# A change to a kernel

A Trainium2 kernel in raw Bass. Each change is traced through the code before it is run; then its result is given, and at the end why.

## The inputs

The reference program's inputs, by name, type and shape:

~~~text
L0_attn_x: float32 [8, 512, 128]
L0_attn_w_qkv: float32 [384, 128]
L0_attn_w_out: float32 [128, 128]
L0_ffn_ln1_g: float32 [128]
L0_ffn_ln1_b: float32 [128]
L0_ffn_ln2_g: float32 [128]
L0_ffn_ln2_b: float32 [128]
L0_ffn_w_qkv: float32 [128, 384]
L0_ffn_w_o: float32 [128, 128]
L0_ffn_w_gate: float32 [128, 8]
L0_ffn_w1: float32 [8, 128, 512]
L0_ffn_b1: float32 [8, 512]
L0_ffn_w2: float32 [8, 512, 128]
L0_ffn_b2: float32 [8, 128]
~~~

## The kernel

This version passes the check below. Parts that the changes do not touch are left out, as marked.

~~~python
from contextlib import ExitStack
import numpy as np
import concourse.bass as bass
from concourse import mybir
F32 = mybir.dt.float32
BF16 = mybir.dt.bfloat16
U32 = mybir.dt.uint32
I32 = mybir.dt.int32
ALU = mybir.AluOpType
ACT = mybir.ActivationFunctionType
AX_X = mybir.AxisListType.X
P = 128
B, T, C = 8, 512, 128
NT = T // P
# ... lines 15 to 19 left out
TOP = 2
NEG = -3e38
N = B * T
WEIGHT, PLACE = C, C + 1
ROW = C + 2
CHOICES = TOP * NT
BLK = P
BLOCKS = TOP * N // BLK + E - 1
EARLY = 6
EARLY_BLOCKS = TOP * EARLY * T // BLK - (E - 1)
# ... lines 30 to 34 left out
SETTLED = TOP * EARLY * T // BLK + E - 1
SEG = N + BLK
SEG_BLOCKS = N // BLK
SPARE = BLOCKS - TOP * N // BLK
TABLE_ROWS = E * SEG + SPARE * BLK
X_DEPTH = 12
# ... lines 41 to 44 left out
H_LAG, Y_LAG = 1, 3
PACK_W1, PACK_B1 = 0, F
FIRST = F + FT
PACK_W2, PACK_B2 = FIRST, FIRST + FT * C
PACK = PACK_B2 + C
W_QKV = (0, 4 * C)
W_OUT = (3 * C, 7 * C)
# ... lines 52 to 58 stand in the diff
TILES_R = 2
GS = H // TILES_R
STACK_K = 48
SCORE_K = 50
# ... lines 63 to 79 left out
def layer(u):
    return LOCAL if u < B else CAUSAL
def real(u):
    return 0 <= u < UNITS
PAIRS = {LOCAL: 14, CAUSAL: 20}
LEAD = {LOCAL: 3, CAUSAL: 5}
BEFORE = [sum(PAIRS[layer(v)] for v in range(u)) for u in range(UNITS + 1)]
PAIRS_ALL = BEFORE[UNITS]
ITERATIONS = range(-2, UNITS)
LAST = UNITS - 1
CHAIN = {"values": (0, 1), "copy": 1, "turn": 3, "on": 5, "out": 7, "moments": 8, "variances": 10, "root": 11, "apply": 12, "xf": 14,
         "logits": 16, "copy_rows": 17, "choose": 18, "gap": 20, "rank": 20, "place": 20, "weigh": 22, "plan": 24, "send": 24, "tails": 28}
SETTLED_SHARES = EARLY // 2
ADD_OUTPUTS = {SETTLED + 1 + 2 * share + 3 * choice: (share, choice) for choice in range(TOP) for share in range(SETTLED_SHARES)}
FIRST_FINAL = SETTLED + 13
BLOCK_MOMENTS = {FIRST_FINAL + n: (0, n) for n in range(4)}
BLOCK_VARIANCE = FIRST_FINAL + 4
# ... lines 97 to 102 stand in the diff
    return [n for n in range(m - Y_LAG + (m > CLOSE), last + 1) if 0 <= n < BLOCKS]
def steps(it):
    return 6 if it == -2 else PAIRS[layer(it)]
def score_pair(kind, k):
    if kind == LOCAL:
# ... lines 108 to 118 left out
def values_of(kind):
    if kind == LOCAL:
        return [(k,) for k in range(14)]
    return [tuple(5 * g + k for k in ks) for g in range(4) for ks in ((0, 1), (2, 3), (4,))]
VALUES = {kind: values_of(kind) for kind in (LOCAL, CAUSAL)}
# ... lines 124 to 126 left out
def value_step(kind, n):
    first = n % HALF_VALUES[kind] == 0
    return VALUES[kind][n][-1] + (3 if kind == LOCAL and first else 2)
VALUE_OF_PAIR = {kind: [next(n for n, pairs in enumerate(VALUES[kind]) if k in pairs) for k in range(PAIRS[kind])]
                 for kind in (LOCAL, CAUSAL)}
def values_at(it, k):
    out = []
    for u, step in ((it - 1, k + steps(it - 1) if it > -2 else 0), (it, k)):
        if real(u):
            out += [(u, n) for n in range(len(VALUES[layer(u)])) if value_step(layer(u), n) == step]
    return out
def maxima_table():
    table = {}
    for u in range(UNITS):
# ... lines 141 to 146 left out
        n = PAIRS[layer(u)]
        for i, slot in enumerate(slots):
            table.setdefault(slot, []).extend((u, m) for m in range(n * i // len(slots), n * (i + 1) // len(slots)))
    return table
MAXIMA = maxima_table()
# ... lines 152 to 171 stand in the diff
    return out
def turns_at(it, k):
    return real(it - 1) and k == TURN_STEP
JOB = {job: n + 1 for n, job in enumerate(job for it in range(-2, UNITS + 1) for k in range(steps(it)) for job in jobs_at(it, k))}
def ring_tables():
    order = []
    for it in ITERATIONS:
        for k in range(steps(it)):
            if real(it):
                order.append(("score", BEFORE[it] + k))
            order += [("max", BEFORE[u] + m) for u, m in MAXIMA.get((it, k), ())]
# ... lines 183 to 188 left out
def build(nc, x_t_in, x_in, w_in_all, pack_in, out):
    ctx = ExitStack()
    with ctx:
        def sb(name, shape, dt=F32):
            return ctx.enter_context(nc.sbuf_tensor(name, shape, dt))
        def sem(name):
            return ctx.enter_context(nc.semaphore(name))
        resid = sb("resid", [P, B, NT, C])
# ... lines 197 to 203 left out
        ident = sb("ident", [P, P])
# ... lines 205 to 216 left out
        h_in = sb("h_in", [P, NT, C])
# ... lines 218 to 226 left out
        o_norm = sb("o_norm", [P, NT, C])
        o_norm_t = sb("o_norm_t", [P, T])
        moe_in_t = sb("moe_in_t", [P, T])
        y = sb("y", [P, NT, C])
        stats = sb("stats", [P, NT, 6])
        mean_var = sb("mean_var", [P, NT, 2])
        var_eps = sb("var_eps", [P, 2, NT])
# ... lines 234 to 240 stand in the diff
        top_idf = sb("top_idf", [P, NT, TOP])
        gap = sb("gap", [P, NT])
        gap_exp = sb("gap_exp", [P, NT])
        gap_sum = sb("gap_sum", [P, NT])
        onehot = sb("onehot", [P, 2 * CHOICES + 1, E], BF16)
        chosen = onehot[:, CHOICES:2 * CHOICES, :]
        tri_b = sb("tri_b", [P, P], BF16)
        square_b = sb("square_b", [P, P], BF16)
# ... lines 249 to 255 stand in the diff
        blocks_of = sb("blocks_of", [P, E])
        end_block = sb("end_block", [P, E])
        skip_rows = sb("skip_rows", [P, E])
        next_less = sb("next_less", [P, E])
# ... lines 260 to 297 left out
        side_ps = ctx.enter_context(nc.psum_tensor("side_ps", [P, 2, T], F32))
        o_ps, misc = side_ps[:, 0, :], side_ps[:, 1, :]
        turn_ps, hidden_ps, y_ps = ([pair_ps[RING_AT["score", PAIRS_ALL - i][0]][:, half, :] for half in range(2)] for i in (3, 2, 1))
        scratch = nc.dram_tensor("parts_dram", (2, SLOTS, P, T), BF16, kind="Internal").ap()
        table = nc.dram_tensor("rows_dram", (TABLE_ROWS, ROW), F32, kind="Internal").ap()
        outputs = nc.dram_tensor("outputs_dram", (TOP * N, C), F32, kind="Internal").ap()
        ROUTE = ("vals", "idx", "idf", "eq0", "eq1", "sum", "w0")
        PLACING = ("at", "next", "own", "sum", "rows")
        PIECE_STATS = [(last - first) // 2 for first, last in PIECES]
        FINAL_BEFORE = [sum(n + 2 for n in PIECE_STATS[:i]) for i in range(len(PIECES) + 1)]
        first_weights, weights_in = sem("first_weights"), sem("weights_in")
        moe_w = sem("moe_w")
        ones_made = sem("ones_made")
        ones_in = sem("ones_in")
        masks_made, masks_cut = sem("masks_made"), sem("masks_cut")
        va_cleared, va_ready = sem("va_cleared"), sem("va_ready")
        ranks_made = sem("ranks_made")
        xt_in = [sem(f"xt_in{i}") for i in range(2)]
        tok_in = [sem(f"tok_in{i}") for i in range(2)]
        misc_filled, misc_taken = sem("misc_filled"), sem("misc_taken")
        h_ready = sem("h_ready")
        projected, high_ready, rest_ready = sem("projected"), sem("high_ready"), sem("rest_ready")
        middle_ready, low_ready = sem("middle_ready"), sem("low_ready")
        stored_high, stored_low = sem("stored_high"), sem("stored_low")
        stack_in = [sem(f"stack_in{i}") for i in range(STACKS)]
        max_filled, max_done, max_merged = sem("max_filled"), sem("max_done"), sem("max_merged")
        shift_hi, shift_lo = sem("shift_hi"), sem("shift_lo")
        shift_in = [sem(f"shift_in{i}") for i in range(STACKS)]
        score_filled, exp_done, masked = sem("score_filled"), sem("exp_done"), sem("masked")
        pv_done, o_copied = sem("pv_done"), sem("o_copied")
# ... lines 328 to 336 stand in the diff
        bx_in = [sem(f"bx_in{i}") for i in range(X_DEPTH)]
        bx_ps, bx_sb = sem("bx_ps"), sem("bx_sb")
        hidden_filled, hidden_ready = sem("hidden_filled"), sem("hidden_ready")
        block_ps, biased, block_done = sem("block_ps"), sem("biased"), sem("block_done")
        y_out = [sem(f"y_out{i}") for i in range(X_DEPTH)]
        y_in = [sem(f"y_in{i}") for i in range(len(PIECES))]
        halves_ready = sem("halves_ready")
        final_sums, final_done = sem("final_sums"), sem("final_done")
        final_root, final_shift = sem("final_root"), sem("final_shift")
        act_result, dve_result, result_out = sem("act_result"), sem("dve_result"), sem("result_out")
        by_choice = outputs.rearrange("(r p n) c -> r p n c", r=TOP, p=P)
# ... lines 348 to 350 left out
        def final(n, width):
            return final_sb[:, n * B * NT:(n + width) * B * NT].rearrange("p (t w) -> p t w", w=width)
# ... lines 353 to 369 left out
        def _(sp):
            sp.dma_start(weights[:, 0:2 * C], w_in_all[:, 0:2 * C]).then_inc(first_weights, 16)
            sp.dma_start(x_t[0][:, :], x_t_in[0]).then_inc(xt_in[0], 16)
            sp.dma_start(weights[:, 2 * C:W_ALL], w_in_all[:, 2 * C:W_ALL]).then_inc(weights_in, 16)
# ... lines 374 to 378 left out
            def load_x_t(u):
                sp.wait_ge(misc_filled, JOB["v", u - 2])
                sp.dma_start(x_t[u % 2][:, :], x_t_in[u]).then_inc(xt_in[u % 2], 16)
            def load_x_tok(u):
                if u >= 2:
                    sp.wait_ge(misc_taken, JOB["out", u - 2])
# ... lines 385 to 412 left out
            def load_shift(u):
                sp.wait_ge(misc_taken, JOB["shift", u])
# ... lines 415 to 417 left out
            for it in ITERATIONS:
# ... lines 419 to 423 left out
                if real(it + 3) and it + 3 >= 2 and layer(it + 3) == LOCAL:
                    load_x_t(it + 3)
                if real(it) and layer(it) == LOCAL:
                    load_x_tok(it)
                if real(it) and layer(it) == CAUSAL:
                    sp.dma_start(pack[:, it - B, :], pack_in[:, it - B, :]).then_inc(moe_w, 16)
                if it == B:
                    sp.wait_ge(null_ready, 2)
                    sp.dma_start(table[E * SEG:TABLE_ROWS, :].rearrange("(p r) c -> p r c", p=P),
                                 null_row[:, :].unsqueeze(1).to_broadcast([P, SPARE * BLK // P, ROW])).then_inc(spared, 16)
                if real(it + 1):
                    load_shift(it + 1)
            def null_tail(e):
                end = nc.values_load(segment_end[0:1, e:e + 1], engines=[mybir.EngineType.SP], min_val=e * SEG, max_val=e * SEG + N)
                sp.dma_start(table[bass.ds(end, BLK), :], null_row[:, :]).then_inc(tails_out, 16)
            def load_block(n):
# ... lines 440 to 442 left out
                if starts_group(n):
                    first_rows.update(words(block_row, n, group_end(n), mybir.EngineType.SP, TABLE_ROWS - BLK))
                sp.dma_start(block_x[i], table[bass.ds(first_rows[n], BLK), :]).then_inc(bx_in[i], 16)
            first_rows = {}
# ... lines 447 to 457 stand in the diff
                if CHAIN["tails"] <= n < CHAIN["tails"] + E:
                    if n == CHAIN["tails"]:
                        sp.wait_ge(ends_ready, 1)
                    null_tail(n - CHAIN["tails"])
# ... lines 462 to 465 left out
            for piece in range(len(PIECES)):
                if 1 <= piece <= len(HALVES):
                    sp.wait_ge(y_in[HALVES[piece - 1]], TOP * 16)
# ... lines 469 to 474 left out
        def _(pool):
# ... lines 476 to 509 left out
            def late_constants():
                nc.gpsimd.memset(null_row[:, 0:PLACE], 0.0).then_inc(null_ready, 1)
# ... lines 512 to 533 left out
            def mask(u, k):
# ... lines 535 to 537 left out
                if layer(u) == LOCAL:
# ... lines 539 to 555 left out
                    nc.gpsimd.affine_select(out=blocks[:, 0:8:2, :], in_=blocks[:, 0:8:2, :], compare_op=ALU.is_ge, fill=0.0, base=0,
                                            pattern=[[0, 4], [1, P]], channel_multiplier=-1).then_inc(masked, 1)
            def send(b, j):
                if j == 0:
# ... lines 560 to 568 stand in the diff
                    nc.gpsimd.tensor_tensor(rstd[:, :, :], var_eps[:, :, :], neg_half[:, :, :], ALU.pow).then_inc(rstd_done, 1)
                else:
                    nc.gpsimd.tensor_tensor(rstd[:, 0, :], var_eps[:, 0, :], neg_half[:, 0, :], ALU.pow).then_inc(rstd_done, 1)
            def add_residual(w):
                b = w - B
                pool.wait_ge(misc_taken, JOB["out", w])
                nc.gpsimd.dma_start(resid[:, b, :, :], y[:, :, :], accum_op=ALU.add).then_inc(sum_ready, 16)
            for it in ITERATIONS:
                w = it - 1
# ... lines 578 to 594 stand in the diff
                place = block_x[n % X_DEPTH][:, PLACE:ROW].bitcast(U32)
                nc.gpsimd.indirect_dma_start(out=outputs[:, :], out_offset=bass.IndirectOffsetOnAxis(ap=place, axis=0),
                                             in_=block_y[n % Y_DEPTH], in_offset=None, bounds_check=TOP * N - 1,
                                             oob_is_err=False).then_inc(y_out[n % X_DEPTH], 16)
            pool.wait_ge(pv_done, VALUES_ALL)
            nc.gpsimd.memset(halves, -0.5).then_inc(halves_ready, 1)
# ... lines 601 to 607 stand in the diff
                    pool.wait_ge(y_in[share], choice * 16)
                nc.gpsimd.dma_start(sum_tiles[:, tiles(share), :], by_choice[choice][:, tiles(share), :], accum_op=ALU.add
                                    ).then_inc(y_in[share], 16)
            def final_power(piece):
                pool.wait_ge(final_done, FINAL_BEFORE[piece + 1])
                nc.gpsimd.tensor_tensor(final_rstd[:, tiles(piece), :], final_var[:, tiles(piece), :], halves[:, tiles(piece), :],
                                        ALU.pow).then_inc(final_root, 1)
# ... lines 615 to 622 stand in the diff
                if n in ADD_OUTPUTS:
                    add_outputs(*ADD_OUTPUTS[n])
            for piece in range(len(PIECES)):
                final_power(piece)
        @block.scalar
        def _(act):
# ... lines 629 to 637 left out
            def copy_o(u, half):
# ... lines 639 to 641 left out
                nc.scalar.activation(o_t[:, half, :], o_ps[:, :], ACT.Copy).then_inc(o_copied, 1)
            def make_h(u):
                b = u - B
                act.wait_ge(x1_ready, b + 1)
                if b:
                    act.wait_ge(misc_filled, JOB["xt", u - 1])
# ... lines 648 to 650 left out
            def take_xt(u):
                act.wait_ge(misc_filled, JOB["xt", u])
                act.wait_ge(misc_filled, JOB["v", u - 2])
                nc.scalar.activation(x_t[u % 2][:, :], misc[:, :], ACT.Identity, scale=norms[:, 0:1], bias=norms[:, 1:2]
                                     ).then_inc(misc_taken, 1)
            def high_part(u):
# ... lines 657 to 659 left out
                for side in range(2):
                    act.wait_ge(projected, 2 * u + side + 1)
                    nc.scalar.activation(parts[:, 0, side, :], pair_ps[RING_AT["project", u][0]][:, side, :], ACT.Copy).then_inc(high_ready, 1)
            def middle_part(u):
                act.wait_ge(rest_ready, 2 * u + 2)
                nc.scalar.activation(parts[:, 1, :, :], rest[:, :, :], ACT.Copy).then_inc(middle_ready, 1)
            def take_v(u):
                act.wait_ge(misc_filled, JOB["v", u])
# ... lines 668 to 671 left out
                nc.scalar.activation(place, misc[:, :].rearrange("p (t h d) -> p t h d", t=NT, d=HD), ACT.Copy).then_inc(misc_taken, 1)
            def take_on(w):
                act.wait_ge(misc_filled, JOB["on", w])
                if w:
                    act.wait_ge(misc_filled, JOB["out", w - 1])
                nc.scalar.activation(o_norm_t[:, :], misc[:, :], ACT.Copy).then_inc(misc_taken, 1)
            def take_xf(w):
                act.wait_ge(misc_filled, JOB["xf", w])
                if w > B:
                    act.wait_ge(misc_filled, JOB["logits", w - 1])
                nc.scalar.activation(moe_in_t[:, :], misc[:, :], ACT.Identity, scale=norms[:, 2:3], bias=norms[:, 3:4]
                                     ).then_inc(misc_taken, 1)
# ... lines 684 to 692 stand in the diff
                    act.wait_ge(shift_in[(u - 1) % STACKS], ((u - 1) // STACKS + 1) * SHIFT_LOADS)
                nc.scalar.activation(shift_t[:, :], misc[0:4 * GS, :], ACT.Copy).then_inc(misc_taken, 1)
            def exp_gap(w):
                b = w - B
# ... lines 697 to 700 left out
            for it in ITERATIONS:
# ... lines 702 to 704 left out
                for k in range(steps(it)):
# ... lines 706 to 714 left out
                    if "on" in before:
                        take_on(before["on"])
                    if "xf" in before:
                        take_xf(before["xf"])
                    if real(it):
                        exponent(it, k)
                    if k == 2 and real(w):
                        copy_o(w, 1)
                    if real(it) and k == value_step(layer(it), HALF_VALUES[layer(it)] - 1) + 1:
# ... lines 724 to 732 stand in the diff
            def activate(n):
                act.wait_ge(hidden_filled, n + 1)
                if n >= H_DEPTH:
                    act.wait_ge(block_ps, n - H_DEPTH + 1)
# ... lines 737 to 740 left out
            for n in range(BLOCKS):
                m = n + H_LAG
                if m == CHAIN["on"]:
                    take_on(LAST)
                if m == CHAIN["xf"]:
                    take_xf(LAST)
                if m == CHAIN["copy_rows"]:
                    copy_rows(LAST)
                if m == CHAIN["gap"]:
                    exp_gap(LAST)
                activate(n)
                if m == CHAIN["copy"]:
                    copy_o(LAST, 1)
# ... lines 754 to 764 left out
        def _(dve):
# ... lines 766 to 789 left out
            def split_shift(u):
                tops = row_max[u % 2][:, 0:NT, :, :]
                dve.wait_ge(max_done, BEFORE[u + 1])
                if layer(u) == CAUSAL:
                    thirds = row_max[u % 2][:, NT:3 * NT + 1:NT, :, :]
                    nc.vector.tensor_reduce(tops[:, 2, :, :], thirds.rearrange("p n r g -> p r g n"), AX_X, ALU.max).then_inc(max_merged, 1)
                    dve.wait_ge(max_merged, u - B + 1)
                if u:
                    dve.wait_ge(misc_filled, JOB["shift", u - 1])
# ... lines 799 to 812 left out
            def divide(w):
                turned_ps = side_ps if w == LAST else pair_ps[RING_AT["turn", w][0]]
# ... lines 815 to 820 left out
                if w:
                    dve.wait_ge(misc_filled, JOB["on", w - 1])
                nc.vector.tensor_tensor(o_norm[:, :, :].rearrange("p t (h d) -> p (t h) d", d=HD), view[:, :, 0:HD],
                                        inv_sum[:, :].unsqueeze(2).to_broadcast([P, NT * H, HD]), ALU.mult).then_inc(divided, 1)
            def add_input(w):
                dve.wait_ge(misc_filled, JOB["out", w])
                proj = misc[:, :].rearrange("p (t c) -> p t c", c=C)
                if layer(w) == LOCAL:
                    dve.wait_ge(tok_in[w % 2], (w // 2 + 1) * 16)
                    if w:
                        dve.wait_ge(x1_ready, w)
                    nc.vector.tensor_tensor(y[:, :, :], proj, x_tok[w % 2][:, :, :], ALU.add).then_inc(misc_taken, 1)
                else:
                    b = w - B
# ... lines 835 to 841 stand in the diff
                for t in range(NT):
                    last = nc.vector.bn_stats(stats[:, t, :], y[:, t, :])
                last.then_inc(stats_done, 1)
                dve.wait_ge(stats_done, w + 1)
                for t in range(NT):
                    last = nc.vector.bn_aggr(mean_var[:, t, :], stats[:, t, :])
                last.then_inc(mean_done, 1)
            def variances(w):
                dve.wait_ge(mean_done, w + 1)
                if w:
                    dve.wait_ge(rstd_done, w)
# ... lines 853 to 858 stand in the diff
                    nc.vector.tensor_tensor(h_part[:, :], var_eps[:, 0, :], rstd[:, 0, :], ALU.mult).then_inc(h_part_done, 1)
                    for t in range(NT):
                        nc.vector.tensor_scalar(resid[:, w, t, :], y[:, t, :], mean_var[:, t, 0:1], rstd[:, 0, t:t + 1],
                                                ALU.subtract, ALU.mult)
                    dve.wait_ge(h_part_done, w + 1)
                    nc.vector.tensor_tensor(h_scale[:, w, :], h_part[:, :], rstd[:, 1, :], ALU.mult).then_inc(x1_ready, 1)
                else:
# ... lines 866 to 875 stand in the diff
                if w > B:
                    dve.wait_ge(routed, (w - B) * len(ROUTE))
                dve.wait_ge(misc_filled, JOB["logits", w])
                nc.vector.tensor_copy(logits[:, :, :].rearrange("p t e -> p (t e)"), misc[:, 0:NT * E]).then_inc(misc_taken, 1)
            def top_two(w):
                dve.wait_ge(misc_taken, JOB["logits", w])
                for t in range(NT):
                    last = nc.vector.max(top_val[:, t, :], logits[:, t, :])
                last.then_inc(routed, 1)
            def choose(w):
                b = w - B
# ... lines 887 to 890 left out
                for t in range(NT):
                    nc.vector.max_index(top_idx[:, t, :], top_val[:, t, :], logits[:, t, :])
                nc.vector.tensor_tensor(gap[:, :], top_val[:, :, 1], top_val[:, :, 0], ALU.subtract).then_inc(routed, 1)
                dve.wait_ge(routed, done["idx"])
                nc.vector.tensor_copy(top_idf[:, :, :], top_idx[:, :, 0:TOP]).then_inc(routed, 1)
                dve.wait_ge(routed, done["idf"])
                dve.wait_ge(ranks_made, 2)
                if b:
                    dve.wait_ge(misc_filled, JOB["rank", w - 1])
                    dve.wait_ge(placing, b * len(PLACING))
                for r in range(TOP):
                    nc.vector.tensor_tensor(chosen[:, r * NT:(r + 1) * NT, :], expert_ids[:, :, :],
                                            top_idf[:, :, r:r + 1].to_broadcast([P, NT, E]), ALU.is_equal).then_inc(routed, 1)
            def place(w):
                b = w - B
                done = {name: b * len(PLACING) + (i + 1) for i, name in enumerate(PLACING)}
                earlier = misc[:, 0:(CHOICES + 1) * E].rearrange("p (n e) -> p n e", e=E)
                dve.wait_ge(misc_filled, JOB["rank", w])
                if b:
                    dve.wait_ge(placing, b * len(PLACING))
                nc.vector.tensor_tensor(row_of[:, :, :], earlier[:, 0:CHOICES, :], next_row[:, :].unsqueeze(1).to_broadcast([P, CHOICES, E]),
                                        ALU.add).then_inc(placing, 1)
                dve.wait_ge(placing, done["at"])
                nc.vector.tensor_tensor(next_row[:, :], next_row[:, :], earlier[:, CHOICES, :], ALU.add).then_inc(misc_taken, 1)
                nc.vector.tensor_tensor(row_of[:, :, :], row_of[:, :, :], chosen, ALU.mult).then_inc(placing, 2)
# ... lines 916 to 934 stand in the diff
                          "rows", "done_end", "done", "start_a", "start_b", "end_a", "blocks_a")
            LATE_PLAN = ("used", "blocks", "end_b", "blocks_b", "end_terms", "end", "skip", "past", "run", "wrap", "expert", "limited",
                         "past_rows", "rows")
            early = {name: i + 1 for i, name in enumerate(EARLY_PLAN)}
            late = {name: len(EARLY_PLAN) + i + 1 for i, name in enumerate(LATE_PLAN)}
            segment = block_from[:, :, 0]
            def plan_early():
                blocks = [P, EARLY_BLOCKS, E]
                dve.wait_ge(placing, EARLY * len(PLACING))
                dve.wait_ge(plan_consts, 2)
                dve.wait_ge(low_ready, UNITS)
                nc.vector.tensor_scalar(next_less[:, :], next_row[:, :], -float(BLK), None, ALU.add).then_inc(planning, 1)
# ... lines 947 to 952 left out
                nc.vector.tensor_reduce(blocks_of[:, :], block_used, AX_X, ALU.add).then_inc(planning, 1)
                nc.vector.tensor_reduce(begun_of[:, :], block_begun, AX_X, ALU.add).then_inc(planning, 1)
# ... lines 955 to 958 left out
                nc.vector.tensor_reduce(end_block[:, :], end_terms[:, 0:E, 0:E], AX_X, ALU.add).then_inc(planning, 1)
                nc.vector.tensor_scalar(skip_rows[:, :], blocks_of[:, :], -float(BLK), float(SEG), ALU.mult, ALU.add).then_inc(planning, 1)
# ... lines 961 to 964 left out
                nc.vector.tensor_reduce(block_f[:, 0, :], early_past, AX_X, ALU.add).then_inc(planning, 1)
# ... lines 966 to 970 left out
                nc.vector.tensor_reduce(block_f[:, 1, :], early_past, AX_X, ALU.add).then_inc(planning, 1)
                dve.wait_ge(planning, early["rows"])
                nc.vector.scalar_tensor_tensor(out=block_row[:, 0:EARLY_BLOCKS], in0=block_no[:, 0:EARLY_BLOCKS], scalar=float(BLK),
                                               in1=block_f[:, 1, :], op0=ALU.mult, op1=ALU.add).then_inc(planned, 1)
# ... lines 975 to 978 left out
                nc.vector.scalar_tensor_tensor(out=run_start[:, 0:E], in0=done_of[:, :], scalar=float(BLK), in1=segment,
                                               op0=ALU.mult, op1=ALU.add).then_inc(planning, 1)
                nc.vector.scalar_tensor_tensor(out=run_start[:, E:RUNS], in0=begun_of[:, :], scalar=float(BLK), in1=segment,
                                               op0=ALU.mult, op1=ALU.add).then_inc(planning, 1)
                nc.vector.scalar_tensor_tensor(out=run_end[:, 0:E], in0=begun_of[:, :], scalar=float(BLK), in1=segment,
                                               op0=ALU.mult, op1=ALU.add).then_inc(planning, 1)
                nc.vector.tensor_tensor(run_blocks[:, 0:E], begun_of[:, :], done_of[:, :], ALU.subtract).then_inc(planning, 1)
            def plan_late(part):
                blocks = [P, LATE_BLOCKS, RUNS]
                if part == 0:
                    dve.wait_ge(placing, B * len(PLACING))
                    dve.wait_ge(misc_taken, JOB["rank", LAST])
# ... lines 991 to 995 left out
                    nc.vector.tensor_reduce(blocks_of[:, :], block_used, AX_X, ALU.add).then_inc(planning, 1)
                if part == 1:
                    dve.wait_ge(planning, late["blocks"])
                    nc.vector.scalar_tensor_tensor(out=run_end[:, E:RUNS], in0=blocks_of[:, :], scalar=float(BLK), in1=segment,
                                                   op0=ALU.mult, op1=ALU.add).then_inc(planning, 1)
# ... lines 1001 to 1004 left out
                if part == 2:
                    dve.wait_ge(planning, late["end_terms"])
                    nc.vector.tensor_reduce(run_last[:, :], end_terms, AX_X, ALU.add).then_inc(planning, 1)
# ... lines 1008 to 1012 left out
                if part == 4:
                    dve.wait_ge(planning, late["past"])
                    nc.vector.tensor_reduce(block_f[:, 0, 0:LATE_BLOCKS], late_past, AX_X, ALU.add).then_inc(planning, 1)
# ... lines 1016 to 1029 left out
                if part == 7:
                    dve.wait_ge(planning, late["past_rows"])
                    nc.vector.tensor_reduce(block_f[:, 1, 0:LATE_BLOCKS], late_past, AX_X, ALU.add).then_inc(planning, 1)
                    dve.wait_ge(planning, late["rows"])
                    nc.vector.scalar_tensor_tensor(out=block_row[:, LATE_AT:LATE_AT + LATE_BLOCKS], in0=block_f[:, 1, 0:LATE_BLOCKS],
                                                   scalar=run_start[:, 0:1], in1=late_rows, op0=ALU.add, op1=ALU.add).then_inc(planned, 1)
            PARTS_OF_PLAN = 8
            expert_of = {}
            def copy_first(n):
# ... lines 1039 to 1042 left out
                nc.vector.tensor_copy(block_w[n % W_DEPTH], pack[:, bass.ds(expert_of[n], 1), PACK_W1:FIRST].rearrange("p e w -> p (e w)")
                                      ).then_inc(w_ready, 1)
            for it in ITERATIONS:
                w = it - 1
                for k in range(steps(it)):
                    before = dict(jobs_at(it, k - 1))
                    if it == LAST and k == 0:
                        plan_early()
                    if real(it + 1) and k == steps(it) - LEAD[layer(it)]:
# ... lines 1052 to 1057 left out
                        add_input(before["out"])
                    if "logits" in before:
                        take_logits(before["logits"])
                    for u, m in MAXIMA.get((it, k), ()):
# ... lines 1062 to 1079 stand in the diff
                        for n in range(W_DEPTH):
# ... lines 1081 to 1087 stand in the diff
                if n >= 2:
                    dve.wait_ge(hidden_filled, n - 1)
                nc.vector.tensor_scalar(block_xt[n % 2], turn_ps[n % 2][:, 0:BLK], norms[:, 2:3], norms[:, 3:4], ALU.mult, ALU.add
                                        ).then_inc(bx_sb, 1)
            def finish(n):
                if n >= Y_DEPTH:
                    dve.wait_ge(y_out[(n - Y_DEPTH) % X_DEPTH], ((n - Y_DEPTH) // X_DEPTH + 1) * 16)
                second_bias = pack[:, bass.ds(expert_of[n], 1), PACK_B2:PACK].rearrange("p e c -> p (e c)")
                dve.wait_ge(block_ps, n + 1)
                nc.vector.tensor_tensor(block_y[n % Y_DEPTH], y_ps[n % 2][:, 0:C], second_bias, ALU.add).then_inc(biased, 1)
                dve.wait_ge(biased, n + 1)
                nc.vector.tensor_scalar(block_y[n % Y_DEPTH], block_y[n % Y_DEPTH], block_x[n % X_DEPTH][:, WEIGHT:WEIGHT + 1], None,
# ... lines 1100 to 1105 stand in the diff
                nc.vector.tensor_tensor(sum_tiles[:, own, :], sum_tiles[:, own, :], second_tiles[:, own, :], ALU.add).then_inc(final_sums, 1)
            def final_moments(piece, n):
                first = PIECES[piece][0] + 2 * n
                if piece in HALVES:
                    dve.wait_ge(final_sums, TOP * (HALVES.index(piece) + 1))
                else:
                    dve.wait_ge(y_in[piece], TOP * 16)
# ... lines 1113 to 1115 left out
            def final_variance(piece):
# ... lines 1117 to 1122 left out
                nc.vector.tensor_scalar(final_var[:, tiles(piece), :], final_mean[:, tiles(piece), 1:2], EPS, None, ALU.add).then_inc(final_done, 1)
# ... lines 1124 to 1132 left out
            for m in range(BLOCKS + Y_LAG):
                if m < BLOCKS:
                    take_block(m)
                if m == CHAIN["turn"]:
                    divide(LAST)
                if m == CHAIN["out"]:
                    add_input(LAST)
                if m == CHAIN["moments"]:
# ... lines 1141 to 1146 stand in the diff
                    take_logits(LAST)
                    top_two(LAST)
                if m == CHAIN["choose"]:
                    choose(LAST)
                if m == CHAIN["place"]:
                    place(LAST)
                if m == CHAIN["weigh"]:
                    weigh(LAST)
                if 0 <= m - CHAIN["plan"] < PARTS_OF_PLAN:
                    plan_late(m - CHAIN["plan"])
# ... lines 1157 to 1188 left out
        def _(pe):
# ... lines 1190 to 1271 left out
            def times_v(u, n):
# ... lines 1273 to 1275 left out
                if n == 0:
                    pe.wait_ge(misc_taken, JOB["v", u])
# ... lines 1278 to 1290 left out
            def turn_h(u):
                pe.wait_ge(h_ready, u - B + 1)
# ... lines 1293 to 1295 left out
            def project(u):
                if layer(u) == LOCAL:
                    pe.wait_ge(xt_in[u % 2], (u // 2 + 1) * 16)
                else:
                    pe.wait_ge(misc_taken, JOB["xt", u])
# ... lines 1301 to 1312 left out
            def turn_o(w):
# ... lines 1314 to 1316 left out
                if w == LAST:
                    pe.wait_ge(misc_taken, JOB["on", w] - 1)
# ... lines 1319 to 1322 left out
                for t in range(NT):
                    for half in range(2):
                        at = (2 * t + half) % 4 * P
                        last = nc.tensor.transpose(pair[:, t // 2, at:at + P], o_t[:, half, t * P:(t + 1) * P], ident[:, :])
                last.then_inc(turned, 1)
            def turn_on(w):
                pe.wait_ge(divided, w + 1)
                for t in range(NT):
                    last = nc.tensor.transpose(misc[:, t * P:(t + 1) * P], o_norm[:, t, :], ident[:, :])
                last.then_inc(misc_filled, 1)
            def out_project(w):
                for t in range(NT):
                    last = nc.tensor.matmul(misc[:, t * C:(t + 1) * C], o_norm_t[:, t * P:(t + 1) * P], wo[layer(w)], start=True, stop=True)
                last.then_inc(misc_filled, 1)
            def turn_shift(u):
                pe.wait_ge(shift_lo, u + 1)
                for t in range(NT):
                    last = nc.tensor.matmul(misc[0:4 * GS, t * P:(t + 1) * P], shift[:, t, :, :, :].rearrange("p r s g -> p (r s g)"),
                                            ident_b[:, :], start=True, stop=True)
                last.then_inc(misc_filled, 1)
# ... lines 1343 to 1349 stand in the diff
                    last = nc.tensor.matmul(misc[:, t * E:(t + 1) * E], moe_in_t[:, t * P:(t + 1) * P], wg, start=True, stop=True)
                last.then_inc(misc_filled, 1)
            def rank(w):
                pe.wait_ge(routed, (w - B) * len(ROUTE) + 5)
                width = CHOICES + 1
                for d in range(width):
                    shifted = onehot[:, CHOICES - d:CHOICES - d + width, :].rearrange("p n e -> p (n e)")
                    last = nc.tensor.matmul(misc[:, 0:width * E], square_b[:, :] if d else tri_b[:, :], shifted,
                                            start=(d == 0), stop=(d == CHOICES))
                last.then_inc(misc_filled, 1)
            for it in ITERATIONS:
                for k in range(steps(it)):
                    if real(it):
                        scores(it, k)
                    if it == -1 and ("shift", 0) in jobs_at(it, k):
                        pe.wait_ge(misc_taken, JOB["shift", 0] - 1)
                        turn_shift(0)
                    for u, m in MAXIMA.get((it, k), ()):
# ... lines 1368 to 1374 left out
                    for name, u in jobs_at(it, k):
                        if JOB[name, u] > 1:
                            pe.wait_ge(misc_taken, JOB[name, u] - 1)
# ... lines 1378 to 1395 left out
            def turn_block(n):
# ... lines 1397 to 1401 left out
                nc.tensor.transpose(turn_ps[n % 2][:, 0:BLK], block_x[n % X_DEPTH][:, 0:C], ident[:, :]).then_inc(bx_ps, 1)
# ... lines 1403 to 1426 left out
            for m in range(BLOCKS + Y_LAG):
# ... lines 1428 to 1431 left out
                if m == CHAIN["out"]:
                    pe.wait_ge(misc_taken, JOB["out", LAST] - 1)
# ... lines 1434 to 1436 left out
                if m == CHAIN["logits"]:
                    pe.wait_ge(misc_taken, JOB["logits", LAST] - 1)
                    gate(LAST)
                if m == CHAIN["rank"]:
                    pe.wait_ge(misc_taken, JOB["rank", LAST] - 1)
# ... lines 1442 to 1481 left out
~~~

## The check

Each version is built for the chip and then run in the instruction-level simulator with its race detector on. The run must end, and the outputs must be finite and agree with the reference within bounds. A version can fail by a data race, a semaphore race, a deadlock, NaN or inf, wrong values, a read of memory that it has not written, or a refusal by the build. The simulator fills memory that was never written with NaN and refuses most reads of bytes that still belong to an earlier tile.

## Change 1, to the kernel above

~~~diff
--- before.py
+++ after.py
@@ -52,7 +52,7 @@
 W_GATE = 8 * C
 W_NORM = W_GATE + E
 W_ALL = W_NORM + 4
-LOCAL, CAUSAL = 0, 1
+LOCAL, CAUSAL, CLOSING = 0, 1, 2
 UNITS = 2 * B
 HALF = P // 2
 WIN = P + HALF
@@ -97,6 +97,7 @@
 PIECES = ((0, 8), (8, 16), (16, 24), (24, 28), (28, 32))
 ACT_SHARE = (5, 5, 5, 4, 2)
 HALVES = (3, 4)
+LATE_SUMS = 2
 CLOSE = BLOCKS - 4
 def second_at(m):
     last = m - Y_LAG + (m >= CLOSE)
@@ -152,20 +153,29 @@
 JOBS = {
     LOCAL: {0: ("xt",), 1: ("v",), 5: ("on",), 7: ("out",), 11: ("shift",)},
     CAUSAL: {0: ("xt",), 2: ("v",), 5: ("on",), 7: ("out",), 14: ("xf",), 15: ("logits",), 16: ("shift",), 18: ("rank",)},
+    CLOSING: {4: ("on",), 6: ("out",), 9: ("xf",), 11: ("logits",), 13: ("rank",)},
 }
 JOB_UNIT = {"xt": 2, "v": 1, "shift": 1, "on": -1, "out": -1, "xf": -1, "logits": -1, "rank": -1}
 TURN_STEP = 3
-MOMENTS = {LOCAL: 11, CAUSAL: 9}
-ROOT = {LOCAL: 12, CAUSAL: 10}
-APPLY = {LOCAL: 5, CAUSAL: 12}
+MOMENTS = {LOCAL: 11, CAUSAL: 9, CLOSING: 7}
+ROOT = {LOCAL: 12, CAUSAL: 10, CLOSING: 7}
+APPLY = {LOCAL: 5, CAUSAL: 12, CLOSING: 8}
 ADD_RESIDUAL = 14
+COPY_ROWS = {CAUSAL: 16, CLOSING: 10}
+CHOOSE = {CAUSAL: 17, CLOSING: 12}
+GAP = {CAUSAL: 18, CLOSING: 12}
+WEIGH = {CAUSAL: 19, CLOSING: 14}
+FIRST_COPIES = 15
+LAST_SENDS = 14
+def stage(it):
+    return CLOSING if it == LAST else layer(it)
 def project_at(it, k):
     if it < 0:
         return k if it == -2 and 0 <= k < 2 else None
     return it + 2 if real(it + 2) and k == (0 if layer(it + 2) == LOCAL else 1) else None
 def jobs_at(it, k):
     out = []
-    for name in JOBS[layer(it)].get(k, ()):
+    for name in JOBS[stage(it)].get(k, ()):
         u = it + JOB_UNIT[name]
         if real(u) and (name not in ("xt", "xf", "logits", "rank") or layer(u) == CAUSAL):
             out.append((name, u))
@@ -234,7 +244,7 @@
         rstd = sb("rstd", [P, 2, NT])
         h_part = sb("h_part", [P, NT])
         h_scale = sb("h_scale", [P, B, NT])
-        rows = sb("rows", [P, TOP, NT, ROW])
+        rows = [sb(f"rows{i}", [P, TOP, NT, ROW]) for i in range(2)]
         logits = sb("logits", [P, NT, E])
         top_val = sb("top_val", [P, NT, 8])
         top_idx = sb("top_idx", [P, NT, 8], U32)
@@ -249,7 +259,7 @@
         next_row = sb("next_row", [P, E])
         row_of = sb("row_of", [P, CHOICES, E])
         row_f = sb("row_f", [P, CHOICES])
-        row_at = sb("row_at", [P, CHOICES], U32)
+        row_at = [sb(f"row_at{i}", [P, CHOICES], U32) for i in range(2)]
         places = sb("places", [P, B, TOP, NT], U32)
         null_row = sb("null_row", [P, ROW])
         segment_end = sb("segment_end", [P, E], U32)
@@ -328,9 +338,10 @@
         turned, inv_ready, divided = sem("turned"), sem("inv_ready"), sem("divided")
         stats_done, mean_done, var_done = sem("stats_done"), sem("mean_done"), sem("var_done")
         rstd_done, h_part_done, x1_ready = sem("rstd_done"), sem("h_part_done"), sem("x1_ready")
-        applied, sum_ready = sem("applied"), sem("sum_ready")
+        applied, sum_ready, late_sums = sem("applied"), sem("sum_ready"), sem("late_sums")
         routed, gap_exped, rows_copied, rows_ready = sem("routed"), sem("gap_exped"), sem("rows_copied"), sem("rows_ready")
-        placing, rows_out = sem("placing"), sem("rows_out")
+        placing = sem("placing")
+        rows_out = [sem(f"rows_out{i}") for i in range(2)]
         null_ready, spared, tails_out = sem("null_ready"), sem("spared"), sem("tails_out")
         planning, plan_consts, planned, ends_ready = sem("planning"), sem("plan_consts"), sem("planned"), sem("ends_ready")
         w_ready = sem("w_ready")
@@ -447,11 +458,13 @@
             sp.wait_ge(moe_w, E * 16)
             sp.wait_ge(score_filled, BEFORE[LAST])
             sp.wait_ge(planned, 1)
-            sp.wait_ge(rows_out, EARLY * CHOICES * 16)
+            for i in range(2):
+                sp.wait_ge(rows_out[i], EARLY // 2 * CHOICES * 16)
             for n in range(BLOCKS):
                 if n == EARLY_BLOCKS:
                     sp.wait_ge(planned, 2)
-                    sp.wait_ge(rows_out, B * CHOICES * 16)
+                    for i in range(2):
+                        sp.wait_ge(rows_out[i], B // 2 * CHOICES * 16)
                     sp.wait_ge(tails_out, E * 16)
                     sp.wait_ge(spared, 16)
                 load_block(n)
@@ -560,9 +573,9 @@
                     pool.wait_ge(placing, (b + 1) * len(PLACING))
                     pool.wait_ge(rows_copied, b + 1)
                     pool.wait_ge(rows_ready, b + 1)
-                nc.gpsimd.indirect_dma_start(out=table[:, :], out_offset=bass.IndirectOffsetOnAxis(ap=row_at[:, j:j + 1], axis=0),
-                                             in_=rows[:, j // NT, j % NT, :], in_offset=None, bounds_check=TABLE_ROWS - 1,
-                                             oob_is_err=False).then_inc(rows_out, 16)
+                nc.gpsimd.indirect_dma_start(out=table[:, :], out_offset=bass.IndirectOffsetOnAxis(ap=row_at[b % 2][:, j:j + 1], axis=0),
+                                             in_=rows[b % 2][:, j // NT, j % NT, :], in_offset=None, bounds_check=TABLE_ROWS - 1,
+                                             oob_is_err=False).then_inc(rows_out[b % 2], 16)
             def root(w):
                 pool.wait_ge(var_done, w + 1)
                 if layer(w) == LOCAL:
@@ -578,17 +591,19 @@
                 for k in range(steps(it)):
                     if real(it):
                         mask(it, k)
-                    if real(w) and k == ROOT[layer(w)]:
+                    if real(w) and k == (ROOT[CLOSING] if it == LAST else ROOT[layer(w)]):
                         root(w)
-                    if real(w) and layer(w) == CAUSAL and k == ADD_RESIDUAL:
+                    if real(w) and layer(w) == CAUSAL and it != LAST and k == ADD_RESIDUAL:
                         add_residual(w)
                     if real(it - 2) and layer(it - 2) == CAUSAL and k < CHOICES:
                         send(it - 2 - B, k)
+                    if it == LAST and k >= LAST_SENDS:
+                        send(B - 2, k - LAST_SENDS)
                     if it == UNITS - 2 and k == 13:
                         plan_constants()
                 if it == -1:
                     late_constants()
-            for j in range(CHOICES):
+            for j in range(PAIRS[CAUSAL] - LAST_SENDS, CHOICES):
                 send(B - 2, j)
             def send_block(n):
                 pool.wait_ge(block_done, n + 1)
@@ -601,7 +616,7 @@
             pool.wait_ge(halves_ready, 1)
             def add_outputs(share, choice):
                 if (share, choice) == (0, 0):
-                    pool.wait_ge(sum_ready, B * 16)
+                    pool.wait_ge(sum_ready, (B - LATE_SUMS) * 16)
                     for i in range(X_DEPTH):
                         pool.wait_ge(y_out[i], len(range(i, SETTLED, X_DEPTH)) * 16)
                 if choice:
@@ -615,8 +630,6 @@
             for n in range(BLOCKS):
                 if n + Y_LAG + 1 == CHAIN["root"]:
                     root(LAST)
-                if n + Y_LAG + 1 == CHAIN["apply"]:
-                    add_residual(LAST)
                 send_block(n)
                 if 0 <= n + Y_LAG + 1 - CHAIN["send"] < CHOICES:
                     send(B - 1, n + Y_LAG + 1 - CHAIN["send"])
@@ -684,9 +697,9 @@
             def copy_rows(w):
                 b = w - B
                 act.wait_ge(applied, b + 1)
-                if b:
-                    act.wait_ge(rows_out, b * (CHOICES * 16))
-                nc.scalar.activation(rows[:, 1, :, 0:C], rows[:, 0, :, 0:C], ACT.Copy).then_inc(rows_copied, 1)
+                if b >= 2:
+                    act.wait_ge(rows_out[b % 2], b // 2 * (CHOICES * 16))
+                nc.scalar.activation(rows[b % 2][:, 1, :, 0:C], rows[b % 2][:, 0, :, 0:C], ACT.Copy).then_inc(rows_copied, 1)
             def take_shift(u):
                 act.wait_ge(misc_filled, JOB["shift", u])
                 if u:
@@ -724,9 +737,9 @@
                         copy_o(it, 0)
                     if project_at(it, k - 1) is not None:
                         middle_part(project_at(it, k - 1))
-                    if real(w) and layer(w) == CAUSAL and k == 16:
+                    if real(w) and layer(w) == CAUSAL and k == COPY_ROWS[stage(it)]:
                         copy_rows(w)
-                    if real(w) and layer(w) == CAUSAL and k == 18:
+                    if real(w) and layer(w) == CAUSAL and k == GAP[stage(it)]:
                         exp_gap(w)
                     if k == steps(it) - 1 and real(it + 3) and layer(it + 3) == CAUSAL:
                         make_h(it + 3)
@@ -835,7 +848,7 @@
                     dve.wait_ge(x1_ready, B)
                     if b:
                         dve.wait_ge(applied, b)
-                        dve.wait_ge(sum_ready, b * 16)
+                        dve.wait_ge(sum_ready, min(b, B - LATE_SUMS) * 16)
                     nc.vector.tensor_tensor(y[:, :, :], proj, resid[:, b, :, :], ALU.add).then_inc(misc_taken, 1)
             def moments(w):
                 dve.wait_ge(misc_taken, JOB["out", w])
@@ -853,6 +866,9 @@
                 if layer(w) == LOCAL:
                     nc.vector.tensor_scalar(var_eps[:, 1, :], mean_var[:, :, 1], 1.0 + EPS, EPS * EPS, ALU.mult, ALU.add)
                 nc.vector.tensor_scalar(var_eps[:, 0, :], mean_var[:, :, 1], EPS, None, ALU.add).then_inc(var_done, 1)
+            def add_late(w):
+                dve.wait_ge(misc_taken, JOB["out", w])
+                nc.vector.tensor_tensor(resid[:, w - B, :, :], resid[:, w - B, :, :], y[:, :, :], ALU.add).then_inc(late_sums, 1)
             def apply(w):
                 dve.wait_ge(rstd_done, w + 1)
                 if layer(w) == LOCAL:
@@ -866,10 +882,11 @@
                     b = w - B
                     if b:
                         dve.wait_ge(misc_filled, JOB["xf", w - 1])
-                        dve.wait_ge(rows_out, b * (CHOICES * 16))
                         dve.wait_ge(rows_copied, b)
+                    if b >= 2:
+                        dve.wait_ge(rows_out[b % 2], b // 2 * (CHOICES * 16))
                     for t in range(NT):
-                        last = nc.vector.tensor_scalar(rows[:, 0, t, 0:C], y[:, t, :], mean_var[:, t, 0:1], rstd[:, 0, t:t + 1],
+                        last = nc.vector.tensor_scalar(rows[b % 2][:, 0, t, 0:C], y[:, t, :], mean_var[:, t, 0:1], rstd[:, 0, t:t + 1],
                                                        ALU.subtract, ALU.mult)
                     last.then_inc(applied, 1)
             def take_logits(w):
@@ -916,19 +933,19 @@
                 dve.wait_ge(placing, done["own"])
                 nc.vector.tensor_reduce(row_f[:, :], row_of[:, :, :], AX_X, ALU.add).then_inc(placing, 1)
                 dve.wait_ge(placing, done["sum"])
-                if b:
-                    dve.wait_ge(rows_out, b * (CHOICES * 16))
-                nc.vector.tensor_copy(row_at[:, :], row_f[:, :]).then_inc(placing, 1)
+                if b >= 2:
+                    dve.wait_ge(rows_out[b % 2], b // 2 * (CHOICES * 16))
+                nc.vector.tensor_copy(row_at[b % 2][:, :], row_f[:, :]).then_inc(placing, 1)
             def weigh(w):
                 b = w - B
                 done = {name: b * len(ROUTE) + (i + 1) for i, name in enumerate(ROUTE)}
-                weight = [rows[:, r, :, WEIGHT:WEIGHT + 1].rearrange("p t c -> p (t c)") for r in range(TOP)]
+                weight = [rows[b % 2][:, r, :, WEIGHT:WEIGHT + 1].rearrange("p t c -> p (t c)") for r in range(TOP)]
                 dve.wait_ge(gap_exped, b + 1)
                 nc.vector.tensor_scalar(gap_sum[:, :], gap_exp[:, :], 1.0, None, ALU.add).then_inc(routed, 1)
                 dve.wait_ge(routed, done["sum"])
                 nc.vector.reciprocal(weight[0], gap_sum[:, :]).then_inc(routed, 1)
                 for r in range(TOP):
-                    nc.vector.tensor_copy(rows[:, r, :, PLACE:ROW].bitcast(U32).rearrange("p t c -> p (t c)"), places[:, b, r, :])
+                    nc.vector.tensor_copy(rows[b % 2][:, r, :, PLACE:ROW].bitcast(U32).rearrange("p t c -> p (t c)"), places[:, b, r, :])
                 dve.wait_ge(routed, done["w0"])
                 nc.vector.tensor_tensor(weight[1], gap_exp[:, :], weight[0], ALU.mult).then_inc(rows_ready, 1)
             EARLY_PLAN = ("less", "used", "begun", "blocks", "begun_of", "end_terms", "end", "skip", "past", "expert", "limited", "past_rows",
@@ -1062,18 +1079,20 @@
                         maximum(u, m)
                     if project_at(it, k - 1) is not None:
                         low_part(project_at(it, k - 1))
-                    if real(w) and k == MOMENTS[layer(w)]:
+                    if real(w) and k == (MOMENTS[CLOSING] if it == LAST else MOMENTS[layer(w)]):
                         moments(w)
                         variances(w)
+                        if it == LAST:
+                            add_late(w)
                     if real(w - 1) and layer(w - 1) == LOCAL and k == APPLY[LOCAL]:
                         apply(w - 1)
-                    if real(w) and layer(w) == CAUSAL and k == APPLY[CAUSAL]:
+                    if real(w) and layer(w) == CAUSAL and k == APPLY[stage(it)]:
                         apply(w)
                     if "logits" in before:
                         top_two(before["logits"])
-                    if real(w) and layer(w) == CAUSAL and k == 17:
+                    if real(w) and layer(w) == CAUSAL and k == CHOOSE[stage(it)]:
                         choose(w)
-                    if it == LAST and k == 13:
+                    if it == LAST and k == FIRST_COPIES:
                         dve.wait_ge(planned, 1)
                         dve.wait_ge(moe_w, E * 16)
                         dve.wait_ge(score_filled, BEFORE[LAST])
@@ -1081,7 +1100,7 @@
                             copy_first(n)
                     if "rank" in before:
                         place(before["rank"])
-                    if real(w) and layer(w) == CAUSAL and k == 19:
+                    if real(w) and layer(w) == CAUSAL and k == WEIGH[stage(it)]:
                         weigh(w)
             def take_block(n):
                 dve.wait_ge(bx_ps, n + 1)
@@ -1100,6 +1119,7 @@
                                         ALU.mult).then_inc(block_done, 1)
             def final_sums_of(piece):
                 own = tiles(piece)
+                dve.wait_ge(late_sums, LATE_SUMS)
                 dve.wait_ge(y_in[piece], TOP * 16)
                 nc.vector.tensor_tensor(sum_tiles[:, own, :], sum_tiles[:, own, :], first_tiles[:, own, :], ALU.add).then_inc(final_sums, 1)
                 dve.wait_ge(final_sums, TOP * HALVES.index(piece) + 1)
@@ -1141,6 +1161,7 @@
                     moments(LAST)
                 if m == CHAIN["variances"]:
                     variances(LAST)
+                    add_late(LAST)
                 if m == CHAIN["apply"]:
                     apply(LAST)
                 if m == CHAIN["logits"]:
@@ -1343,7 +1364,7 @@
             def turn_moe(w):
                 pe.wait_ge(applied, w - B + 1)
                 for t in range(NT):
-                    last = nc.tensor.transpose(misc[:, t * P:(t + 1) * P], rows[:, 0, t, 0:C], ident[:, :])
+                    last = nc.tensor.transpose(misc[:, t * P:(t + 1) * P], rows[(w - B) % 2][:, 0, t, 0:C], ident[:, :])
                 last.then_inc(misc_filled, 1)
             def gate(w):
                 for t in range(NT):
~~~

### Trace

1. The diff, hunk by hunk.
- CLOSING added; `LATE_SUMS = 2`.
- JOBS, MOMENTS, ROOT and APPLY gain a CLOSING row. COPY_ROWS, CHOOSE, GAP, WEIGH, FIRST_COPIES, LAST_SENDS and `stage` are new. `jobs_at` reads `stage(it)`, so the job steps for it = 15 change.
- `rows`, `row_at` and `rows_out` become pairs indexed by `b % 2`; semaphore `late_sums` is new.
- SP waits on both `rows_out`.
- Pool: send operands, root step, no `add_residual` for w = 14 or 15, sends of b = 6 start at k = 14, `sum_ready` target 96.
- ACT: `copy_rows` waits, steps for rows and gap.
- DVE: `add_input` cap, `add_late`, `apply`, `place`, `weigh`, step tables, FIRST_COPIES 15, `late_sums` wait in `final_sums_of`.
- PE: `turn_moe` operand.

2. Numbers. B = 8, UNITS = 16, LAST = 15. At it = 15, w = 14 and b = 6. `stage(it)` is CLOSING only there; it = 16 in the JOB enumeration stays CAUSAL, so LAST's jobs run on, out, xf, logits, rank. The CLOSING row drops xt, v and shift, whose units would be 17, 16 and 16, none real. Every other job appears once, so JOB loses no key. COPY_ROWS, CHOOSE, GAP and WEIGH lack LOCAL, but `layer(w) == CAUSAL` short-circuits first, and such a w means it >= 9. No KeyError.

3. Can the new steps in it = 15 deadlock?
- PE does its turn at k = 3 (TURN_STEP), then "on" at k = 4, where `turn_on` waits `divided`. The DVE line that places `divide(w)` in the loop is left out. CAUSAL values end at step 19 + 2 = 21, which is k = 1 of the next iteration. `copy_o(w, 1)` at k = 2 feeds the turn at 3, so the data exists before step 4.
- ACT `take_on` comes at k = 5 (`before`). PE "out" at 6 waits JOB - 1, which is that take.
- DVE at k = 7 runs `add_input`, printed before the moments branch of the same step, then moments, variances, `add_late`. Pool root at 7 comes after `mask(it, 7)`. DVE `apply` at 8 waits `rstd_done`; PE xf at 9 waits `applied`.
- ACT at 10 runs `take_xf`, the exponent, then `copy_rows`, which waits `applied`. PE logits at 11 waits the xf take.
- DVE at 12 runs `take_logits`, `top_two`, `choose` in printed order. ACT at 12 runs the exponent and then `exp_gap`, needing only DVE step 12.
- PE rank at 13 waits `routed` 6*7+5. The increments in `choose` reach that: vals, the gap's one for idx, idf, and two equality ones. DVE at 14 runs `place` and then `weigh`, whose `gap_exped` came at ACT step 12.
- Pool at 14 runs `mask(it, 14)` first, then `send(6, 0)`, waiting on DVE step 14.

No wait points to a later step of a waiting engine. A `times_v` by step 13 uses pairs no later than 11, whose masks Pool issued before blocking. The graph is acyclic on the printed lines.

4. Are all sends issued once? At it = 15, `send(5, k)` runs for k = 0..7; `send(6, k-14)` for k = 14..19 gives j = 0..5; the loop `range(PAIRS[CAUSAL] - LAST_SENDS, CHOICES)` is range(6, 8). Eight sends, and j = 0 carries the three waits. b = 7 remains in the chain.

5. The paired `rows_out`. Each choice adds 16, so a batch adds 128.
- `apply` for b = 2 waits `rows_out[0]` >= 128; for b = 6, >= 384; for b = 7, `rows_out[1]` >= 384.
- b = 0 and 1 need none, being first users.
- Could b + 2 fill a wait meant for b? `send(b+2)` waits `rows_copied` and `placing`, both of which follow waits for b's full 128, so DMAs of two batches never share a semaphore in flight.
- That matters because the Trainium skill (DMA: Bandwidth & Descriptors) says only the full increment means the data landed, and that DMAs sharing a semaphore can fill each other's counts.
- SP's early wait wants 3*128 on each: b = 0, 2, 4 and 1, 3, 5. b = 6 starts only after 384. Later it wants 4*128. Both totals are reachable.
- Progress: `apply` for b = 7 needs b = 5's sends, issued at it = 15, k < 8; b = 6 needs b = 4's, issued at it = 14.

6. Who fills `rows[1]` before its first read? For b = 1, `apply` writes columns 0..C-1 of choice 0, `copy_rows` those of choice 1, `weigh` WEIGHT and PLACE for both. `send` waits `rows_copied`, `rows_ready` and `placing`, with `row_at[1]` written in `place`. `turn_moe` reads `rows[(w-B)%2]` after `applied`. Overwriting is guarded by `misc_filled` xf of w-1, `rows_copied` b and `rows_out`. `weigh` prints no `rows_out` wait of its own, but follows on DVE the `apply` that waited. Closed.

7. `add_late`: resid += y on DVE.
- `dve.wait_ge(misc_taken, JOB["out", w])` means `add_input` has finished writing y and reading resid. The Trainium skill (VectorE: DVE Perf Modes) warns that DRAIN does not make a same-engine read-after-write safe; here a semaphore covers it.
- Does `make_h`'s read of resid race? Its h feeds the projection, scores and "out" of that same unit, so that `misc_filled` follows it.
- Does `add_input(15)` overwrite y while `add_late(14)` reads it? It waits `applied` >= 7, raised by `apply(14)`, queued after `add_late` on DVE's strict FIFO. After LAST nothing printed writes y again.
- Operands are fp32 SBUF, all 128 partitions, with exact in-place overlap. Legal.

8. `sum_ready`. `add_residual` now runs for w = 8..13, six times, total 96. `add_input` of b = 6 waits min(6, 6)*16 = 96, so Pool's DMA reading y for b = 5 is done. b = 7 also waits 96; the old 112 would never have come. `add_outputs` waits 96 and touches shares 0..2, tiles 0..23, that is b = 0..5. Tiles 24..31 are the HALVES pieces 3 and 4, summed by `final_sums_of`, which waits `late_sums` >= 2. Those two increments come at it = 15, k = 7 and at `CHAIN["variances"]` = 10. `final_moments` for those pieces waits `final_sums`. The removed `add_residual(LAST)` leaves no printed waiter behind.

9. `variances(LAST)` waits `rstd_done`, and `mean_var` is rewritten only after `add_input(15)` waited `applied` 7. `place(14)` alters `next_row` at step 14, after `plan_early` read it at step 0 on the same queue. First copies at k = 15 keep their three waits.

10. Space: `rows` adds 2*4*130*4 = 4160 bytes per partition and `row_at` 32. The total cannot be formed from the printed lines. Two semaphores are added; the full count is not printed.

11. Forecast. No fault was found. The riskiest new access is `add_late`'s read-modify-write of resid and its read of y. It is closed by its `misc_taken` wait in front, by `dve.wait_ge(applied, b)` before y is reused, and by the `late_sums` wait before the sums. The residue is space and left-out users of the renamed tensors. The version is expected to pass.

Verdict before the run: it passes the check (chance of passing: 83 in 100).

### Result

The version passed the check. It also gave the right result on a Trainium2 chip.

## Why change 1 passed

A near version failed with a semaphore race:

~~~text
SemaphoreRace: Pool (I-2255) increments semaphore 157:rows_out from 768 to 784 and is not ordered after SP (I-571)'s wait for it >= 768, which can be met by Pool (I-2192) (incremented it to 656), Pool (I-2197) (incremented it to 672), Pool (I-2203) (incremented it to 688), Pool (I-2209) (incremented it to 704), Pool (I-2214) (incremented it to 720), Pool (I-2219) (incremented it to 736), Pool (I-2224) (incremented it to 752), Pool (I-2232) (incremented it to 768) and also by Pool (I-2197) (incremented it to 672), Pool (I-2203) (incremented it to 688), Pool (I-2209) (incremented it to 704), Pool (I-2214) (incremented it to 720), Pool (I-2219) (incremented it to 736), Pool (I-2224) (incremente [cut]
~~~

From that version to this one:

~~~diff
--- before.py
+++ after.py
@@ -341,5 +341,6 @@
         applied, sum_ready, late_sums = sem("applied"), sem("sum_ready"), sem("late_sums")
         routed, gap_exped, rows_copied, rows_ready = sem("routed"), sem("gap_exped"), sem("rows_copied"), sem("rows_ready")
-        placing, rows_out = sem("placing"), sem("rows_out")
+        placing = sem("placing")
+        rows_out = [sem(f"rows_out{i}") for i in range(2)]
         null_ready, spared, tails_out = sem("null_ready"), sem("spared"), sem("tails_out")
         planning, plan_consts, planned, ends_ready = sem("planning"), sem("plan_consts"), sem("planned"), sem("ends_ready")
@@ -458,9 +459,11 @@
             sp.wait_ge(score_filled, BEFORE[LAST])
             sp.wait_ge(planned, 1)
-            sp.wait_ge(rows_out, EARLY * CHOICES * 16)
+            for i in range(2):
+                sp.wait_ge(rows_out[i], EARLY // 2 * CHOICES * 16)
             for n in range(BLOCKS):
                 if n == EARLY_BLOCKS:
                     sp.wait_ge(planned, 2)
-                    sp.wait_ge(rows_out, B * CHOICES * 16)
+                    for i in range(2):
+                        sp.wait_ge(rows_out[i], B // 2 * CHOICES * 16)
                     sp.wait_ge(tails_out, E * 16)
                     sp.wait_ge(spared, 16)
@@ -573,5 +576,5 @@
                 nc.gpsimd.indirect_dma_start(out=table[:, :], out_offset=bass.IndirectOffsetOnAxis(ap=row_at[b % 2][:, j:j + 1], axis=0),
                                              in_=rows[b % 2][:, j // NT, j % NT, :], in_offset=None, bounds_check=TABLE_ROWS - 1,
-                                             oob_is_err=False).then_inc(rows_out, 16)
+                                             oob_is_err=False).then_inc(rows_out[b % 2], 16)
             def root(w):
                 pool.wait_ge(var_done, w + 1)
@@ -696,5 +699,5 @@
                 act.wait_ge(applied, b + 1)
                 if b >= 2:
-                    act.wait_ge(rows_out, (b - 1) * (CHOICES * 16))
+                    act.wait_ge(rows_out[b % 2], b // 2 * (CHOICES * 16))
                 nc.scalar.activation(rows[b % 2][:, 1, :, 0:C], rows[b % 2][:, 0, :, 0:C], ACT.Copy).then_inc(rows_copied, 1)
             def take_shift(u):
@@ -882,5 +885,5 @@
                         dve.wait_ge(rows_copied, b)
                     if b >= 2:
-                        dve.wait_ge(rows_out, (b - 1) * (CHOICES * 16))
+                        dve.wait_ge(rows_out[b % 2], b // 2 * (CHOICES * 16))
                     for t in range(NT):
                         last = nc.vector.tensor_scalar(rows[b % 2][:, 0, t, 0:C], y[:, t, :], mean_var[:, t, 0:1], rstd[:, 0, t:t + 1],
@@ -932,5 +935,5 @@
                 dve.wait_ge(placing, done["sum"])
                 if b >= 2:
-                    dve.wait_ge(rows_out, (b - 1) * (CHOICES * 16))
+                    dve.wait_ge(rows_out[b % 2], b // 2 * (CHOICES * 16))
                 nc.vector.tensor_copy(row_at[b % 2][:, :], row_f[:, :]).then_inc(placing, 1)
             def weigh(w):
~~~

The easiest place to break was the count of finished row sends. With `rows` and `row_at` doubled, batch b waits only for batch b-2, so two batches of eight sends (8 × 16 = 128) can be in flight together.

The near version kept one `rows_out`. SP waited for `EARLY * CHOICES * 16` = 768, meaning batches 0 to 5. Batch 6 was gated only by `(b - 1) * (CHOICES * 16)` = 640. The message shows this: I-2192 takes the count from 640 to 656, yet 768 can also be met by a set that omits I-2192, and I-2255 (768 to 784) is not ordered after the wait. I-2255 is likely batch 6.

Here `.then_inc(rows_out[b % 2], 16)` splits the count. SP wants 384 on each semaphore. Batches 6 and 7 start only after `rows_out[b % 2]` reaches `b // 2 * (CHOICES * 16)` = 384, so neither can help fill it.

The rule is in the message (a wait that different increments can meet) and in the Trainium skill's DMA page, which warns that DMAs in flight sharing a semaphore can pass a wait early. In the kernel before the change, `b * (CHOICES * 16)` held each batch until the previous one had landed, so one semaphore sufficed.

The trace in hindsight. The forecast was right. Step 5 decided it: it asks "Could b + 2 fill a wait meant for b?" and closes it with `placing` and `rows_copied`, each behind the full 128 of the earlier batch. Its totals recount: 3 × 128 = 384 early and 4 × 128 = 512 late on each semaphore.

One detail of step 3 is false: it lists the `vals` increment of `routed` among those in `choose`, but `top_two` makes it, in the same DVE step just before; the count of five stands. 

Step 3 rested on the left-out line that places `divide(w)`, and step 7 on left-out lines of `make_h`; the pass covers both in the simulator. The pass also settles step 10's space and semaphore doubts. The right result on the chip is one run, and agrees.

To carry over. When a buffer is doubled so that two batches of DMAs may be in flight, recheck every wait on their completion semaphore, including those on other engines: a total on one shared semaphore may be met by the later batch, while one semaphore per slot keeps the count exact.
